# A change to a kernel

A Trainium2 kernel in raw Bass. Each change is traced through the code before it is run; then its result is given, and at the end why.

## The inputs

From the reference program:

~~~python
kernel_name = 'mk_decoder_postln_d2_seqx_r8_4d0361'
~~~

The reference program's inputs, by name, type and shape:

~~~text
x: float32 [4, 256, 128]
ctx_1024: float32 [4, 256, 128]
L0_attn_Wq: float32 [128, 1024]
L0_attn_bq: float32 [1024]
L0_attn_Wk: float32 [128, 1024]
L0_attn_bk: float32 [1024]
L0_attn_Wv: float32 [128, 1024]
L0_attn_bv: float32 [1024]
L0_attn_Wo: float32 [1024, 128]
L0_attn_bo: float32 [128]
L0_xattn_Wq: float32 [128, 1024]
L0_xattn_Wkv: float32 [128, 2048]
L0_xattn_Wo: float32 [1024, 128]
L0_xattn_null_kv: float32 [2, 64]
L0_xattn_q_scale: float32 [64]
L0_xattn_k_scale: float32 [64]
L0_xattn_ln_in_g: float32 [128]
L0_xattn_ln_in_b: float32 [128]
L0_xattn_ln_ctx_g: float32 [128]
L0_xattn_ln_ctx_b: float32 [128]
L0_xattn_ln_out_g: float32 [128]
L0_xattn_ln_out_b: float32 [128]
L0_ffn_ln1_g: float32 [128]
L0_ffn_ln1_b: float32 [128]
L0_ffn_ln2_g: float32 [128]
L0_ffn_ln2_b: float32 [128]
L0_ffn_Wq: float32 [128, 128]
L0_ffn_bq: float32 [128]
L0_ffn_Wk: float32 [128, 128]
L0_ffn_bk: float32 [128]
L0_ffn_Wv: float32 [128, 128]
L0_ffn_bv: float32 [128]
L0_ffn_Wp: float32 [128, 128]
L0_ffn_bp: float32 [128]
L0_ffn_gate_W: float32 [128, 8]
L0_ffn_gate_b: float32 [8]
L0_ffn_exp_W1: float32 [8, 128, 512]
L0_ffn_exp_b1: float32 [8, 512]
L0_ffn_exp_W2: float32 [8, 512, 128]
L0_ffn_exp_b2: float32 [8, 128]
L1_attn_Wq: float32 [128, 128]
L1_attn_bq: float32 [128]
L1_attn_Wk: float32 [128, 128]
L1_attn_bk: float32 [128]
L1_attn_Wv: float32 [128, 128]
L1_attn_bv: float32 [128]
L1_ffn_w1_w: float32 [512, 128]
L1_ffn_w1_s: float32 [512]
L1_ffn_w2_w: float32 [512, 128]
L1_ffn_w2_s: float32 [512]
L1_ffn_h1_w: float32 [512, 512]
L1_ffn_h1_s: float32 [512]
L1_ffn_h2_w: float32 [512, 512]
L1_ffn_h2_s: float32 [512]
L1_ffn_w3_w: float32 [128, 512]
L1_ffn_w3_s: float32 [128]
~~~

## The kernel

This version passes the check below. Parts that the changes do not touch are left out, as marked.

~~~python
from contextlib import ExitStack
import concourse.bass as bass
from concourse import mybir
F32 = mybir.dt.float32
BF16 = mybir.dt.bfloat16
I32 = mybir.dt.int32
U32 = mybir.dt.uint32
ALU = mybir.AluOpType
ACT = mybir.ActivationFunctionType
AX = mybir.AxisListType
B, S, D = 4, 256, 128
P = 128
NC = B * S // P
CB = S // P
H, A = 16, 64
PAIRS = H // 2
HD = D // H
E, FF = 8, 4 * D
FILL = [1, 1, 1, 1, 2, 3, 2]
ARENA = 40000
FC = FF // P
LN_EPS = 1e-5
NORM_EPS = 1e-12
MASKED = 1e30
COLS = {}
# ... lines 26 to 30 left out
NCOLS = sum(w for _, w in COLS.values())
ROWS = {}
# ... lines 33 to 35 left out
NROWS = sum(w for _, w in ROWS.values())
class Chain:
    def __init__(self, eng, sem):
        self.eng, self.sem, self.n = eng, sem, 0
    def done(self, ins):
        self.n += 1
        ins.then_inc(self.sem, 1)
    def mark(self, ins):
        self.done(ins)
        return self.n
    def after(self, mark):
        self.eng.wait_ge(self.sem, mark)
    def step(self, ins):
        self.done(ins)
        self.eng.wait_ge(self.sem, self.n)
def decoder(nc, t):
    ctx = ExitStack()
    with ctx:
        def sb(name, shape, dt=F32):
            return ctx.enter_context(nc.sbuf_tensor(name, shape, dt))
        def sem(name):
            return ctx.enter_context(nc.semaphore(name))
        RING = 4
        ring = ctx.enter_context(nc.psum_tensor("ring", [P, RING, 512], F32))
        ptb = ctx.enter_context(nc.psum_tensor("ptb", [P, CB, 512], F32))
        obank = ctx.enter_context(nc.psum_tensor("obank", [P, 512], F32))
        misc = ctx.enter_context(nc.psum_tensor("misc", [P, 512], F32))
        x_res = sb("x_res", [P, NC, D])
        ctx_tok = sb("ctx_tok", [P, NC, D])
        cols = sb("cols", [P, NCOLS])
        rows = sb("rows", [P, NROWS])
        ident = sb("ident", [P, P])
        CONSTS = [-0.5, LN_EPS, float(A) ** 0.5, -float(A) ** 0.5]
        const = sb("const", [P, len(CONSTS), 64])
        C_wq, C_wk, C_wv, C_wp = [sb("C_w" + n, [P, D]) for n in "qkvp"]
        M_gw, M_b2 = sb("M_gw", [P, E]), sb("M_b2", [E, D])
        hmask, gmask = sb("hmask", [P, H]), sb("gmask", [P, H // 4])
        causal, identb = sb("causal", [P, P], BF16), sb("identb", [P, P], BF16)
        half = const[:, 0, :]
        def col(name, i=0, lo=0, hi=P):
            o = COLS[name][0] + i
            return cols[lo:hi, o:o + 1]
        def row(name):
            o, w = ROWS[name]
            return rows[:, o:o + w]
        def rowb(name, n):
            return row(name).unsqueeze(1).broadcast_to([P, n, ROWS[name][1]])
        st = sb("st", [P, NC, 6])
        mv = sb("mv", [P, NC, 2])
        veps = sb("veps", [P, NC])
        rstd = sb("rstd", [P, NC])
        xn_all = sb("xn_all", [P, NC * P])
        hat = sb("hat", [P, NC, D])
        y = sb("y", [P, CB, D])
        y2, xhat = sb("y2", [P, CB, D]), sb("xhat", [P, CB, D])
        scrap = sb("scrap", [P, 1])
        topi, iot, iof = sb("topi", [P, NC, E], U32), sb("iot", [P, E], I32), sb("iof", [P, E])
        arena = sb("arena", [P, ARENA])
        taken = [0]
        def take(shape):
            lo, n = taken[0], 1
            for d in shape[1:]:
                n *= d
            taken[0] += n
            assert taken[0] <= ARENA
            names = "abcd"[:len(shape) - 1]
            return arena[0:shape[0], lo:lo + n].rearrange(f"p ({' '.join(names)}) -> p {' '.join(names)}",
                                                          **dict(zip(names, shape[1:])))
# ... lines 104 to 131 left out
        def ln_stats(ch, src, n):
            for i in range(n):
                ins = nc.vector.bn_stats(st[:, i, :], src(i))
            ch.step(ins)
            for i in range(n):
                ins = nc.vector.bn_aggr(mv[:, i, :], st[:, i, :])
            return ins
        def ln_power(ch, n):
            ch.step(nc.gpsimd.tensor_tensor(veps[:, 0:n], mv[:, 0:n, 1], const[:, 1, 0:n], ALU.add))
            return nc.gpsimd.tensor_tensor(rstd[:, 0:n], veps[:, 0:n], half[:, 0:n], ALU.pow)
        TL = 3
        NP = 2 * B * PAIRS
        STEPS = NP + 2 * TL + 8
# ... lines 145 to 180 left out
        def nulls(b, q):
            o = 4 * PAIRS + 4 * q
            return ssn[:, b % 2, o:o + 4].rearrange("p (c h) -> p c h", c=CB)
# ... lines 184 to 195 left out
        wide_dve, wide_pool = sem("wide_dve"), sem("wide_pool")
        def pool_ln(pool, ch, n, dst, src):
            i = n % 2
            pool.wait_ge(var_ready, n + 1)
            ch.step(nc.gpsimd.tensor_tensor(lve[:, :], lmv[:, i, :, 1], const[:, 1, 0:CB], ALU.add))
            ch.step(nc.gpsimd.tensor_tensor(lrs[:, i, :], lve[:, :], half[:, 0:CB], ALU.pow))
            for c in range(CB):
                ins = nc.gpsimd.tensor_scalar(dst[:, c, :], src[:, c, :], lmv[:, i, c, 0:1], lrs[:, i, c:c + 1], ALU.subtract, ALU.mult)
            return ins
        G = 4
        NG = H // G
        NGR = B * NG
        CT = 1
        PR = 3
        VW = 32
        RG = P // G
        SW = P + S
        TU = 3
# ... lines 214 to 216 left out
        qTc, kTc = take([P, 2, S]), take([P, 2, S])
        kzn = take([P, 2, G, S])
        vtn = take([P, 2, CB, H, VW])
        oT4 = [take([P, S]) for i in range(2)]
        pr = take([P, PR, G, SW])
        prT = [take([P, G, CB, S]) for i in range(2)]
        oN, oTn = take([P, 2, CB, D]), take([P, 2, S])
        nmax, nrs = take([P, NGR, 8]), take([P, NGR, 8])
        x1 = take([P, 2, CB, D])
        lmv2, lve2, lrs2 = take([P, B, CB, 2]), take([P, B, CB]), take([P, B, CB])
        ARENA_TOP = taken[0]
# ... lines 228 to 237 left out
        FIRST = -3
        C_AT = NP + 2
        CSTEPS = NGR + CT + 6
# ... lines 241 to 261 left out
        def count_narrow(s):
            for e in c_first[s]:
                misc_at[e] = len(misc_at)
            if 0 <= s - CT - 2 < NGR:
                misc_at["tr", s - CT - 2] = len(misc_at)
            for e in c_then[s]:
                misc_at[e] = len(misc_at)
# ... lines 269 to 282 left out
        U = 2 * E
        HT = NC // 2
        HB = B // 2
# ... lines 286 to 295 left out
        before = {e: [] for e in steps + [("end", 0, 0)]}
# ... lines 297 to 313 left out
        ORDER = steps + [("end", 0, 0)]
        fill, n = {}, 0
# ... lines 316 to 318 left out
        FILLED = n
        def ln_chunks(f):
            kind, hf, i = f
            return range(HT * hf + 2 * i, HT * hf + 2 * i + 2) if kind[2:] == "_f" else range(HT * hf, HT * hf + HT)
# ... lines 323 to 339 left out
        def xbank(f):
            return (obank, misc)[x_at[f] % 2]
        taken[0] = 0
        NT = B * (B + 1) // 2
# ... lines 344 to 355 left out
        with nc.Block() as block:
# ... lines 357 to 388 left out
            def _(act):
                act.dma_start(cols[:, :], t["cols"]).then_inc(loadC, 16)
                act.dma_start(A_wk[:, 0:2 * P], t["A_wk"][:, 0:2 * P]).then_inc(load_first, 16)
                act.wait_ge(cst, 3)
                nc.scalar.activation(scrap[:, :], const[:, 0, 0:1], ACT.Exp)
                act.wait_ge(consts_ready, 1)
                def narrow_step(s):
                    for e in c_first[s]:
                        kind, b = e
                        act.wait_ge(misc_done, misc_at[e] + 1)
                        if kind == "QK":
                            if b >= 2:
                                act.wait_ge(kz_pool, 2 * (b - 1))
                            nc.scalar.activation(kTc[:, b % 2, :], misc[:, S:2 * S], ACT.Identity, bias=col("C_bk"))
                            ins = nc.scalar.activation(qTc[:, b % 2, :], misc[:, 0:S], ACT.Identity, bias=col("C_bq"),
                                                       scale=-float(HD) ** -0.5)
                        elif kind == "V":
                            act.wait_ge(c_ones, 1)
                            if b >= 2:
                                act.wait_ge(c_o_done, NG * (b - 1))
                            ins = nc.scalar.copy(vtn[:, b % 2, :, :, 0:HD], misc[:, 0:S].rearrange("p (c h d) -> p c h d", c=CB, d=HD))
                        else:
                            ins = nc.scalar.activation(oTn[:, b % 2, :], misc[:, 0:S], ACT.Identity, bias=col("C_bv"))
                        ins.then_inc(misc_free, 1)
                    if 0 <= s < NGR:
                        if s >= PR:
                            act.wait_ge(c_pt_done, TU * (s - PR + 1))
                        for r in range(G):
                            if r % 2 == 0:
                                act.wait_ge(c_max, 2 * s + r // 2 + 1)
                            nc.scalar.activation(pr[:, s % PR, r, 0:P], ring[:, r, 0:P], ACT.Exp, bias=nmax[:, s, r:r + 1], scale=-1.0)
                            nc.scalar.activation(pr[:, s % PR, r, P:SW], ring[:, r, P:SW], ACT.Exp, bias=nmax[:, s, G + r:G + r + 1],
                                                 scale=-1.0).then_inc(c_ring_free, 1)
                    if CT <= s < NGR + CT:
                        g = s - CT
                        n = TU * g + 2
                        act.wait_ge(c_pt_done, n + 1)
                        if g >= 2:
                            act.wait_ge(c_o_done, g - 1)
                        nc.scalar.copy(prT[g % 2][:, 2:4, :, P:S].rearrange("p h k q -> p (h k) q"),
                                       ptb[:, n % 2, :].rearrange("p (h q) -> p h q", q=P)).then_inc(c_pt_act, 1)
                    if CT < s <= NGR + CT:
                        g = s - CT - 1
                        act.wait_ge(c_o_done, g + 1)
                        if g >= 2:
                            act.wait_ge(misc_done, misc_at["tr", g - 2] + 1)
                        nc.scalar.copy(oT4[g % 2][:, :], obank[:, 0:S]).then_inc(c_o_free, 1)
                def tail_step(step):
                    for f in before[step]:
                        kind, hf, i = f
                        if kind == "gate":
                            act.wait_ge(gap_ready, hf + 1)
                            nc.scalar.activation(e2[:, HT * hf:HT * hf + HT], gap[:, HT * hf:HT * hf + HT], ACT.Exp).then_inc(e2_ready, 1)
                        elif kind == "mix":
                            act.wait_ge(d_arg, hf + 1)
                            t0, t1 = [HB * k * (HB * k + 1) // 2 for k in (hf, hf + 1)]
                            nc.scalar.activation(sc[:, t0:t1, :], sc[:, t0:t1, :], ACT.Exp, scale=float(HD) ** -0.5).then_inc(d_exp, 1)
                        elif kind == "gate1":
                            act.wait_ge(x_done, x_at[f] + 1)
# ... lines 448 to 452 left out
                    if kind == "mid":
                        if u >= 2:
                            act.wait_ge(out_done, u - 1)
                        for hc in range(FC):
                            n = t_ring_at["mid", u, hc]
                            act.wait_ge(t_ring_done, n + 1)
                            nc.scalar.activation(mid[u % 2][:, hc, :], ring[:, n % RING, :], ACT.Gelu, bias=M_b1[:, u % E, hc:hc + 1])\
                                .then_inc(t_ring_free, 1)
                    elif kind == "gated":
                        n = t_ring_at["gated", u, i, 0]
                        act.wait_ge(t_ring_done, n + 1)
                        nc.scalar.activation(f_a[:, u, i, :], ring[:, n % RING, :], ACT.Silu, scale=col("F_s1", i)).then_inc(silu_ready, 1)
                    elif kind in ("hid1", "hid2"):
                        n = t_ring_at[kind, u, i]
                        dst, s = (f_b, "F_h1") if kind == "hid1" else (f_a, "F_h2")
                        act.wait_ge(t_ring_done, n + 1)
                        nc.scalar.activation(dst[:, u, i, :], ring[:, n % RING, :], ACT.Gelu, scale=col(s, i)).then_inc(t_ring_free, 1)
                for s in range(STEPS):
                    if s - 1 in ssq_at and ssq_at[s - 1][1] == 3:
                        b = ssq_at[s - 1][0]
                        act.wait_ge(o_done, s - TL - 1)
                        nc.scalar.copy(ssn[:, b % 2, :], obank[:, S:S + 8 * PAIRS]).then_inc(ssn_ready, 1)
                    if TL + 2 <= s < NP + TL + 2:
                        g = s - TL - 2
                        bb, q = g // PAIRS, g % PAIRS
                        act.wait_ge(o_done, g + 1)
                        if bb >= 2 and q == 0:
                            act.wait_ge(misc_done, misc_at["out", bb - 2, CB - 1] + 1)
                        if bb < B:
                            nc.scalar.activation(oT[bb % 2][:, q, :], obank[:, 0:S], ACT.Identity, bias=col("A_bv", q)).then_inc(o_free, 1)
                        else:
                            nc.scalar.copy(oT[bb % 2][:, q, :], obank[:, 0:S]).then_inc(o_free, 1)
                    if s < NP:
# ... lines 486 to 489 left out
                        if s < B * PAIRS:
                            nc.scalar.activation(qT[s % 2][:, :], misc[:, 0:S], ACT.Identity, bias=col("A_bq", q), scale=-float(A) ** -0.5)
                            ins = nc.scalar.activation(kT[s % 2][:, :], misc[:, S:2 * S], ACT.Identity, bias=col("A_bk", q))
                        else:
# ... lines 494 to 515 left out
                    for e in ring_extras[s]:
# ... lines 517 to 531 left out
                        elif kind == "Q":
# ... lines 533 to 537 left out
                            nc.scalar.activation(qsq[:, 2 * r:2 * r + 2, :], a, ACT.Square)
                            nc.scalar.activation(qT_all[b % 2][:, 2 * r:2 * r + 2, :], a, ACT.Copy, scale=nqk[:, 0:1]).then_inc(ring_free, 1)
                    if s - C_AT >= FIRST:
                        narrow_step(s - C_AT)
# ... lines 542 to 548 left out
            def _(pe):
                def ring_bank(key):
                    n = ring_at[key]
                    if n >= RING:
                        pe.wait_ge(ring_free, n - RING + 1)
                    return ring[:, n % RING, :]
                def misc_bank(key):
                    if misc_at[key]:
                        pe.wait_ge(misc_free, misc_at[key])
                pe.wait_ge(load_first, 48)
                def t_bank(key):
                    n = t_ring_at[key]
                    if n >= RING:
                        pe.wait_ge(t_ring_free, n - RING + 1)
                    else:
                        pe.wait_ge(c_ring_free, G * NGR)
                    return ring[:, n % RING, :]
                def narrow_tiles(g, u):
                    n = TU * g + u
                    if u == 0:
                        pe.wait_ge(c_ring_free, G * (g + 1))
                    if g == 0 and u < 2:
                        pe.wait_ge(pt_free, CB * NP)
                    elif u == 1:
# ... lines 573 to 575 left out
                    for k in range(4):
                        r, lo = (k, 0) if u == 0 else (2 * (u - 1) + k // 2, P + k % 2 * P)
                        ins = nc.tensor.transpose(ptb[:, n % 2, k * P:(k + 1) * P], pr[:, g % PR, r, lo:lo + P], ident[:, :])
                    ins.then_inc(c_pt_done, 1)
                def narrow_extra(e, s):
                    kind, b = e
                    if misc_at[e]:
                        pe.wait_ge(misc_free, misc_at[e])
                    xb = xn_all[:, b * S:(b + 1) * S]
                    if s == FIRST:
                        pe.wait_ge(loadN, 96)
                    if kind == "QK":
                        nc.tensor.matmul(misc[:, 0:S], C_wq[:, :], xb, start=True, stop=True)
                        ins = nc.tensor.matmul(misc[:, S:2 * S], C_wk[:, :], xb, start=True, stop=True)
                    for c in range(CB):
                        xc = xn_all[:, b * S + c * P:b * S + (c + 1) * P]
                        out = misc[:, c * P:(c + 1) * P]
                        if kind == "V":
                            ins = nc.tensor.matmul(out, xc, C_wv[:, :], start=True, stop=True)
                        elif kind == "OT":
                            if c == 0:
                                pe.wait_ge(misc_free, misc_at["tr", NG * (b + 1) - 1] + 1)
                            ins = nc.tensor.transpose(out, oN[:, b % 2, c, :], ident[:, :])
                        elif kind == "OUT":
                            if c == 0:
                                pe.wait_ge(misc_free, misc_at["OT", b] + 1)
                            ins = nc.tensor.matmul(out, oTn[:, b % 2, c * P:(c + 1) * P], C_wp[:, :], start=True, stop=True)
                        elif kind == "X2":
                            if c == 0:
                                pe.wait_ge(c_xhat, b + 1)
                            ins = nc.tensor.transpose(out, hat[:, CB * b + c, :], ident[:, :])
                        elif kind == "GATE":
                            if c == 0:
                                pe.wait_ge(misc_free, misc_at["X2", b] + 1)
                            ins = nc.tensor.matmul(misc[:, c * E:(c + 1) * E], xc, M_gw[:, :], start=True, stop=True)
                    ins.then_inc(misc_done, 1)
                def narrow_step(s):
                    if 0 <= s < NGR:
                        b, q = s // NG, s % NG
                        pe.wait_ge(kz_pool, 2 * b + q // 2 + 1)
                        if s == 0:
                            pe.wait_ge(ring_free, len(ring_at))
                        for c, cols_c in enumerate((slice(0, P), slice(P, SW))):
                            for r in range(G):
                                if s >= 1 and c == 0:
                                    pe.wait_ge(c_ring_free, G * (s - 1) + r + 1)
                                lanes = slice(RG * r, RG * (r + 1))
                                nc.tensor.matmul(ring[:, r, cols_c], qTc[lanes, b % 2, c * P:(c + 1) * P], kzn[lanes, b % 2, q, 0:(c + 1) * P],
                                                 start=c == 0, stop=c == 1, skip_group_check=True)
                        for r in range(G):
                            nc.tensor.matmul(ring[:, r, :].rearrange("p (x k) -> p x k", k=P)[:, 0:3:2, :], identb[:, :],
                                             causal[:, :].unsqueeze(1).broadcast_to([P, 2, P]), start=False, stop=True,
                                             skip_group_check=True).then_inc(c_ring_done, 1)
                    for e in c_first[s]:
                        narrow_extra(e, s)
                    if CT < s <= NGR + CT:
                        g = s - CT - 1
                        b, q = g // NG, g % NG
                        pe.wait_ge(c_pt_free, 2 * (g + 1))
                        pe.wait_ge(c_pt_act, g + 1)
                        pe.wait_ge(misc_free, misc_at["V", b] + 1)
                        pe.wait_ge(c_ones, 1)
                        if g >= 1:
                            pe.wait_ge(c_o_free, g)
                        else:
                            pe.wait_ge(o_free, NP)
                        for kc in range(CB):
                            for j in range(G):
                                ins = nc.tensor.matmul(obank[VW * j:VW * j + VW, kc * P:S], vtn[:, b % 2, kc, G * j + q, :],
                                                       prT[g % 2][:, j, kc, kc * P:S], start=kc == 0, stop=True, skip_group_check=True)
                        ins.then_inc(c_o_done, 1)
                    if 0 <= s - CT - 2 < NGR:
                        g = s - CT - 2
                        pe.wait_ge(c_o_free, g + 1)
                        pe.wait_ge(misc_free, misc_at["tr", g])
                        for c in range(CB):
                            ins = nc.tensor.transpose(misc[:, c * P:(c + 1) * P], oT4[g % 2][:, c * P:(c + 1) * P], ident[:, :])
                        ins.then_inc(misc_done, 1)
                    if CT <= s < NGR + CT:
                        narrow_tiles(s - CT, 0)
                        narrow_tiles(s - CT, 1)
                    for e in c_then[s]:
                        narrow_extra(e, s)
                    if CT <= s < NGR + CT:
                        narrow_tiles(s - CT, 2)
                def tail_step(step):
                    for f in before[step]:
# ... lines 663 to 675 left out
                        elif kind == "b2":
                            pe.wait_ge(x_free, x_at["wT", hf, 0] + 1)
                            for j in range(HT):
                                ins = nc.tensor.matmul(bank[:, j * P:(j + 1) * P], wT[:, (HT * hf + j) * P:(HT * hf + j + 1) * P], M_b2[:, :],
                                                       start=True, stop=True)
                        elif kind in ("T_c", "T_d", "T_e"):
                            n = hat_at["ln" + kind[1:], hf, 0]
# ... lines 683 to 685 left out
                        elif kind == "proj":
# ... lines 687 to 689 left out
                            j = HT * hf + i
                            ins = nc.tensor.matmul(bank[:, 0:3 * D], xn_all[:, j * P:(j + 1) * P], D_w[:, :], start=True, stop=True)
                        elif kind == "gate1":
                            b = HB * hf + i
                            pe.wait_ge(x_free, x_at["T_d", hf, 0] + 1)
                            for c in range(CB):
                                ins = nc.tensor.matmul(bank[:, c * S:(c + 1) * S], ctxT[:, b, c * P:(c + 1) * P], xn_all[:, b * S:(b + 1) * S],
                                                       start=True, stop=True)
                        elif kind == "gate2":
                            pe.wait_ge(h_ready, HB * (hf + 1))
# ... lines 700 to 706 left out
                    if kind == "mid":
                        e, hf = u % E, u // E
                        pe.wait_ge(loadE[e], 48)
                        for hc in range(FC):
                            nc.tensor.matmul(t_bank(("mid", u, hc)), M_w1[:, e, hc * P:(hc + 1) * P], xn_all[:, hf * 512:(hf + 1) * 512],
                                             start=True, stop=True).then_inc(t_ring_done, 1)
                    elif kind == "out":
                        pe.wait_ge(t_ring_free, t_ring_at["mid", u, FC - 1] + 1)
# ... lines 715 to 724 left out
                    elif kind == "gated":
# ... lines 726 to 728 left out
                        for w, weights in enumerate((F_w1, F_w2)):
                            nc.tensor.matmul(t_bank(("gated", hf, i, w)), weights[:, i * P:(i + 1) * P], xn_all[:, hf * 512:(hf + 1) * 512],
                                             start=True, stop=True).then_inc(t_ring_done, 1)
                    elif kind in ("hid1", "hid2"):
                        hf = u
# ... lines 734 to 756 left out
                for s in range(STEPS):
# ... lines 758 to 866 left out
                    for e in ring_extras[s]:
                        kind, b, r = e
                        c, hf = r // 2, r % 2
                        if kind == "V":
# ... lines 871 to 873 left out
                            w = A_wv[:, hf * 512:(hf + 1) * 512] if b < B else B_wkv[:, H * A + hf * 512:H * A + (hf + 1) * 512]
                            nc.tensor.matmul(ring_bank(e), src, w, start=True, stop=True).then_inc(ring_done, 1)
                        elif kind == "K":
                            pe.wait_ge(loadW["B_wkv"], 16)
# ... lines 878 to 880 left out
                            nc.tensor.matmul(ring_bank(e), cn_all[:, j * P:(j + 1) * P], B_wkv[:, hf * 512:(hf + 1) * 512], start=True,
                                             stop=True).then_inc(ring_done, 1)
                        elif kind == "Q":
                            pe.wait_ge(loadW["B_wq"], 16)
# ... lines 885 to 900 left out
            def _(dve):
# ... lines 902 to 908 left out
                def ln_begin(src):
                    i = lns[0] % 2
                    for c in range(CB):
                        ins = nc.vector.bn_stats(lst[:, c, :], src[:, c, :])
                    ch.step(ins)
                    for c in range(CB):
                        ins = nc.vector.bn_aggr(lmv[:, i, c, :], lst[:, c, :])
                    ins.then_inc(var_ready, 1)
                    lns[0] += 1
                c_ch = Chain(dve, c_dve_steps)
                t_ch = Chain(dve, t_dve)
                def gate(hf):
                    js = slice(HT * hf, HT * hf + HT)
                    for j in range(HT * hf, HT * hf + HT):
                        ins = nc.vector.max(top[:, j, :], logits[:, j, :])
# ... lines 924 to 933 left out
                    dve.wait_ge(iot_ready, 2)
                    for k, dst in enumerate([wa, wb]):
                        t_ch.step(nc.vector.tensor_tensor(dst[:, js, :], iof[:, :].unsqueeze(1).broadcast_to([P, HT, E]),
                                                        topf[:, js, k:k + 1].broadcast_to([P, HT, E]), ALU.is_equal))
                        t_ch.step(nc.vector.tensor_tensor(dst[:, js, :], dst[:, js, :], w01[:, js, k:k + 1].broadcast_to([P, HT, E]), ALU.mult))
                    nc.vector.tensor_tensor(wts[:, js, :], wa[:, js, :], wb[:, js, :], ALU.add).then_inc(wts_ready, 1)
                    dve.wait_ge(wts_ready, hf + 1)
                def half_begin(f):
                    for j in ln_chunks(f):
                        ins = nc.vector.bn_stats(st[:, j, :], x_res[:, j, :])
                    t_ch.step(ins)
                    for j in ln_chunks(f):
                        ins = nc.vector.bn_aggr(mv[:, j, :], st[:, j, :])
                    ins.then_inc(t_var, 1)
                def half_end(f):
                    dve.wait_ge(t_rstd, ln_at["ln" + f[0][2:], f[1], f[2]] + 1)
                    for j in ln_chunks(f):
                        nc.vector.tensor_scalar(x_res[:, j, :], x_res[:, j, :], mv[:, j, 0:1], rstd[:, j:j + 1], ALU.subtract, ALU.mult)\
                            .then_inc(t_hat, 1)
                def scores(hf):
                    for i in range(HB * hf, HB * hf + HB):
                        t0 = i * (i + 1) // 2
                        s3 = sc[:, t0:t0 + i + 1, :]
                        q = qkv[:, i, :, 0:D].unsqueeze(1).broadcast_to([P, i + 1, CB, D])
                        t_ch.step(nc.vector.tensor_tensor(prod[:, 0:i + 1, :, :], qkv[:, 0:i + 1, :, D:2 * D], q, ALU.mult))
                        t_ch.step(nc.vector.tensor_reduce(s3, prod[:, 0:i + 1, :, :].rearrange("p j c (h d) -> p j (c h) d", d=HD), AX.X, ALU.add))
                        t_ch.step(nc.vector.tensor_reduce(smax[:, i, :], s3.rearrange("p j x -> p x j"), AX.X, ALU.max))
                        ins = nc.vector.tensor_tensor(s3, s3, smax[:, i, :].unsqueeze(1).broadcast_to([P, i + 1, CB * H]), ALU.subtract)
                    ins.then_inc(d_arg, 1)
                def mix(hf):
                    dve.wait_ge(d_exp, hf + 1)
                    i0, i1 = HB * hf, HB * hf + HB
                    for i in range(i0, i1):
                        t0 = i * (i + 1) // 2
                        ins = nc.vector.tensor_reduce(ssum[:, i, :], sc[:, t0:t0 + i + 1, :].rearrange("p j x -> p x j"), AX.X, ALU.add)
                    t_ch.step(ins)
                    ss = ssum[:, i0:i1, :]
                    t_ch.step(nc.vector.tensor_scalar(ss, ss, 1.0, None, ALU.add))
                    t_ch.step(nc.vector.reciprocal(ss, ss))
                    for i in range(i0, i1):
                        t0 = i * (i + 1) // 2
                        for c in range(CB):
                            pb = sc[:, t0:t0 + i + 1, c * H:(c + 1) * H].unsqueeze(3).broadcast_to([P, i + 1, H, HD])
                            ins = nc.vector.tensor_tensor(prod[:, 0:i + 1, c, :].rearrange("p j (h d) -> p j h d", d=HD),
                                                          qkv[:, 0:i + 1, c, 2 * D:3 * D].rearrange("p j (h d) -> p j h d", d=HD), pb, ALU.mult)
                        t_ch.step(ins)
                        t_ch.step(nc.vector.tensor_reduce(att[:, i, :], prod[:, 0:i + 1, :, :].rearrange("p j c d -> p (c d) j"), AX.X, ALU.add))
                    a3 = att[:, i0:i1, :].rearrange("p i (x d) -> p (i x) d", d=HD)
                    t_ch.step(nc.vector.tensor_tensor(a3, a3, ss.rearrange("p i x -> p (i x)").unsqueeze(2).broadcast_to([P, HB * CB * H, HD]),
                                                    ALU.mult))
                    xh = x_res[:, HT * hf:HT * hf + HT, :]
                    t_ch.step(nc.vector.tensor_tensor(xh, att[:, i0:i1, :].rearrange("p i (c d) -> p (i c) d", c=CB), xh, ALU.add))
                def narrow_step(s):
                    if 0 <= s < NGR:
                        for r in (0, 2):
                            dve.wait_ge(c_ring_done, G * s + r + 2)
                            nc.vector.tensor_reduce(nmax[:, s, r:r + 2], ring[:, r:r + 2, 0:P], AX.X, ALU.min)
                            nc.vector.tensor_reduce(nmax[:, s, G + r:G + r + 2], ring[:, r:r + 2, P:SW], AX.X, ALU.min).then_inc(c_max, 1)
                    if 0 <= s - CT - 2 < NGR:
                        g = s - CT - 2
                        b, q = g // NG, g % NG
                        prod4 = misc[:, 0:S].rearrange("p (c h v) -> p c h v", c=CB, v=VW)
                        rs = nrs[:, g, :].rearrange("p (c h) -> p c h", c=CB)
                        dve.wait_ge(misc_done, misc_at["tr", g] + 1)
                        c_ch.step(nc.vector.reciprocal(rs, prod4[:, :, :, HD]))
                        if b >= 2 and q == 0:
                            dve.wait_ge(misc_done, misc_at["OT", b - 2] + 1)
                        nc.vector.tensor_tensor(oN[:, b % 2, :, :].rearrange("p c (h j d) -> p c h j d", j=G, d=HD)[:, :, :, q, :],
                                                prod4[:, :, :, 0:HD], rs.unsqueeze(3).broadcast_to([P, CB, G, HD]), ALU.mult)\
                            .then_inc(misc_free, 1)
                    if CT <= s < NGR + CT:
                        g = s - CT
                        if g >= 2:
                            dve.wait_ge(c_o_done, g - 1)
                        for u, dst in enumerate((prT[g % 2][:, :, 0, 0:P], prT[g % 2][:, 0:2, :, P:S].rearrange("p h k q -> p (h k) q"))):
                            n = TU * g + u
                            dve.wait_ge(c_pt_done, n + 1)
                            nc.vector.tensor_copy(dst, ptb[:, n % 2, :].rearrange("p (h q) -> p h q", q=P)).then_inc(c_pt_free, 1)
                    for kind, b in c_dve[s]:
                        dve.wait_ge(c_rstd, b + 1)
                        for c in range(CB):
                            ins = nc.vector.tensor_scalar(hat[:, CB * b + c, :], x1[:, b % 2, c, :], lmv2[:, b, c, 0:1], lrs2[:, b, c:c + 1],
                                                          ALU.subtract, ALU.mult)
                        ins.then_inc(c_xhat, 1)
                    for e in c_then[s]:
                        kind, b = e
                        dve.wait_ge(misc_done, misc_at[e] + 1)
                        xb = x_res[:, CB * b:CB * b + CB, :]
                        if kind == "OUT":
                            nc.vector.tensor_tensor(y[:, :, :], misc[:, 0:CB * D].rearrange("p (c d) -> p c d", c=CB),
                                                    rowb("C_bp", CB), ALU.add).then_inc(misc_free, 1)
                            dve.wait_ge(misc_free, misc_at[e] + 1)
                            c_ch.step(nc.vector.tensor_tensor(x1[:, b % 2, :, :], y[:, :, :], xb, ALU.add))
                            nc.vector.tensor_tensor(xb, x1[:, b % 2, :, :], xb, ALU.add)
                            for c in range(CB):
                                ins = nc.vector.bn_stats(st[:, c, :], x1[:, b % 2, c, :])
                            c_ch.step(ins)
                            for c in range(CB):
                                ins = nc.vector.bn_aggr(lmv2[:, b, c, :], st[:, c, :])
                            ins.then_inc(c_var, 1)
                        elif kind == "X2":
                            nc.vector.tensor_scalar(xn_all[:, b * S:(b + 1) * S], misc[:, 0:S], col("C_ln2_g"), col("C_ln2_b"), ALU.mult,
                                                    ALU.add).then_inc(misc_free, 1)
                        elif kind == "GATE":
                            nc.vector.tensor_tensor(logits[:, CB * b:CB * b + CB, :], misc[:, 0:CB * E].rearrange("p (c e) -> p c e", c=CB),
                                                    rowb("M_gb", CB), ALU.add).then_inc(misc_free, 1)
                def tail_step(step):
# ... lines 1041 to 1095 left out
                    elif kind == "gated":
# ... lines 1097 to 1099 left out
                        a = f_a[:, u, i, :]
                        nc.vector.scalar_tensor_tensor(a, ring[:, n % RING, :], col("F_s2", i), a, ALU.mult, ALU.mult).then_inc(t_ring_free, 2)
                for s in range(STEPS):
                    if TL < s <= NP + TL:
# ... lines 1104 to 1141 left out
                    def normalise(k):
                        if norm:
                            a = probs[g % 4][:, k // 2, k % 2, :]
                            ins = nc.vector.tensor_scalar(a, a, rsum[:, i, q, k // 2, k % 2:k % 2 + 1], None, ALU.mult)
                            if k == 3:
                                ins.then_inc(norm_done, 1)
# ... lines 1148 to 1193 left out
                    for e in dve_extras[s]:
# ... lines 1195 to 1199 left out
                        elif kind == "null_value":
# ... lines 1201 to 1203 left out
                            nc.vector.tensor_copy(flat[0:A, 0:n:H + 2], col("B_nv", 0, 0, A).broadcast_to([A, PAIRS]))
                            nc.vector.tensor_copy(flat[A:P, 1:1 + n:H + 2], col("B_nv", 0, A, P).broadcast_to([A, PAIRS])).then_inc(consts_ready, 1)
                            nc.vector.tensor_scalar(col("C_bq"), col("C_bq"), -float(HD) ** -0.5, None, ALU.mult)
                            nc.vector.scalar_tensor_tensor(nqk[:, :], col("B_qs"), -1.0, col("B_ks"), ALU.mult, ALU.mult)
                        elif kind == "null_key":
                            ch.step(nc.vector.tensor_tensor(nkr[:, :], row("B_nk"), row("B_nk"), ALU.mult))
                            ch.step(nc.vector.tensor_reduce(nks[:, :], nkr[:, :], AX.X, ALU.add))
                            nc.vector.tensor_scalar(nks[:, :], nks[:, :], NORM_EPS ** 2, None, ALU.max).then_inc(null_ss, 1)
                            dve.wait_ge(null_pow, 1)
# ... lines 1213 to 1216 left out
                            ch.step(nc.vector.tensor_tensor(wtmp, B_wq[:, :].rearrange("p (h a) -> p h a", a=A),
                                                            nkr[:, :].unsqueeze(1).broadcast_to([P, H, A]), ALU.mult))
                            nc.vector.tensor_reduce(wnull[:, :], wtmp, AX.X, ALU.add).then_inc(null_ready, 1)
                        elif kind == "ksum":
                            dve.wait_ge(ring_free, ring_at["K", b, 3] + 1)
                            ch.step(nc.vector.tensor_reduce(kss[:, :], ksq[:, :, :], AX.X, ALU.add))
                            nc.vector.tensor_scalar(kss[:, :], kss[:, :], NORM_EPS ** 2, None, ALU.max).then_inc(ksum_ready, 1)
                        elif kind == "qsum":
# ... lines 1225 to 1240 left out
                for s in range(STEPS - C_AT, CSTEPS):
                    narrow_step(s)
                    for step in fill.get(s, []):
                        tail_step(step)
                for step in ORDER[FILLED:]:
                    tail_step(step)
            @block.gpsimd
            def _(pool):
                nc.gpsimd.memset(ident[:, :], 0.0).then_inc(cst, 1)
                pool.wait_ge(cst, 1)
                nc.gpsimd.affine_select(out=ident[:, :], in_=ident[:, :], compare_op=ALU.not_equal, fill=1.0,
                                        base=0, pattern=[[-1, P]], channel_multiplier=1).then_inc(cst, 1)
                for k, value in enumerate(CONSTS):
                    nc.gpsimd.memset(const[:, k, :], value).then_inc(cst, 1)
                pool.wait_ge(cst, 2 + len(CONSTS))
                ch = Chain(pool, wide_pool)
                pool.wait_ge(loadA, 48)
                nc.gpsimd.tensor_tensor(x_res[:, :, :], x_res[:, :, :], rowb("A_bo", NC), ALU.add).then_inc(bo_added, 1)
                pool.wait_ge(cstat, 1)
                ch.step(ln_power(ch, NC))
                for i in range(NC):
                    nc.gpsimd.tensor_scalar(hat[:, i, :], ctx_tok[:, i, :], mv[:, i, 0:1], rstd[:, i:i + 1], ALU.subtract, ALU.mult)\
                        .then_inc(chat, 1)
                pool.wait_ge(null_ss, 1)
                nc.gpsimd.tensor_tensor(nks[:, :], nks[:, :], half[:, 0:1], ALU.pow).then_inc(null_pow, 1)
                ch.step(nc.gpsimd.memset(hmask[:, :], 1.0))
                ch.step(nc.gpsimd.affine_select(out=hmask[:, :], in_=hmask[:, :], compare_op=ALU.is_ge, fill=0.0,
                                                base=0, pattern=[[-HD, H]], channel_multiplier=1))
                ch.step(nc.gpsimd.affine_select(out=hmask[:, :], in_=hmask[:, :], compare_op=ALU.is_ge, fill=0.0,
                                                base=HD - 1, pattern=[[HD, H]], channel_multiplier=-1))
                ch.step(nc.gpsimd.tensor_tensor(gmask[:, :], hmask[:, 0:G], hmask[:, G:2 * G], ALU.add))
                ch.step(nc.gpsimd.tensor_tensor(gmask[:, :], gmask[:, :], hmask[:, 2 * G:3 * G], ALU.add))
                ch.step(nc.gpsimd.tensor_tensor(gmask[:, :], gmask[:, :], hmask[:, 3 * G:4 * G], ALU.add))
                ch.step(nc.gpsimd.memset(causal[:, :], 0.0))
                nc.gpsimd.affine_select(out=causal[:, :], in_=causal[:, :], compare_op=ALU.is_ge, fill=MASKED,
                                        base=0, pattern=[[-1, P]], channel_multiplier=1)
                nc.gpsimd.tensor_copy(identb[:, :], ident[:, :])
                lns = 0
                c_ch = Chain(pool, c_pool_steps)
                nc.gpsimd.iota(iot[:, :], [[1, E]], 0, 0).then_inc(iot_ready, 1)
                pool.wait_ge(iot_ready, 1)
                nc.gpsimd.tensor_copy(iof[:, :], iot[:, :]).then_inc(iot_ready, 1)
                t_ch = Chain(pool, t_pool)
                def narrow_step(s):
                    if s == FIRST:
                        c_ch.step(nc.gpsimd.memset(vtn[:, :, :, :, HD:], 0.0))
                        nc.gpsimd.memset(vtn[:, :, :, :, HD], 1.0).then_inc(c_ones, 1)
                    if -1 <= s < NGR - 1 and (s + 1) % NG == 0:
                        b = (s + 1) // NG
                        pool.wait_ge(misc_free, misc_at["QK", b] + 1)
                        if b >= 2:
                            pool.wait_ge(c_ring_done, G * NG * (b - 1))
                        for j in (0, 2):
                            nc.gpsimd.tensor_tensor(kzn[:, b % 2, j:j + 2, :], kTc[:, b % 2, :].unsqueeze(1).broadcast_to([P, 2, S]),
                                                    gmask[:, j:j + 2].unsqueeze(2).broadcast_to([P, 2, S]), ALU.mult).then_inc(kz_pool, 1)
                    for kind, b in c_then[s]:
                        if kind == "OUT":
                            pool.wait_ge(c_var, b + 1)
                            c_ch.step(nc.gpsimd.tensor_tensor(lve2[:, b, :], lmv2[:, b, :, 1], const[:, 1, 0:CB], ALU.add))
                            nc.gpsimd.tensor_tensor(lrs2[:, b, :], lve2[:, b, :], half[:, 0:CB], ALU.pow).then_inc(c_rstd, 1)
                def tail_step(step):
                    for f in before[step]:
                        if f in ln_at:
                            j, n = ln_chunks(f)[0], len(ln_chunks(f))
                            pool.wait_ge(t_var, ln_at[f] + 1)
                            t_ch.step(nc.gpsimd.tensor_tensor(veps[:, j:j + n], mv[:, j:j + n, 1], const[:, 1, 0:n], ALU.add))
                            nc.gpsimd.tensor_tensor(rstd[:, j:j + n], veps[:, j:j + n], half[:, 0:n], ALU.pow).then_inc(t_rstd, 1)
                for s in range(STEPS):
                    for kind, b, r in misc_extras[s]:
                        if kind == "out" and r == CB - 1:
                            xb = x_res[:, CB * (b % B):CB * (b % B) + CB, :]
                            if b < B:
                                pool_ln(pool, ch, lns, xb, y).then_inc(normed, 1)
                            else:
                                ch.step(pool_ln(pool, ch, lns, y2, y))
                                ch.step(nc.gpsimd.tensor_tensor(y2[:, :, :], y2[:, :, :], rowb("B_out_g", CB), ALU.mult))
                                ch.step(nc.gpsimd.tensor_tensor(y2[:, :, :], y2[:, :, :], rowb("B_out_b", CB), ALU.add))
                                nc.gpsimd.tensor_tensor(y[:, :, :], y2[:, :, :], xb, ALU.add).then_inc(normed, 1)
                            lns += 1
                    for kind, b in dve_extras[s]:
                        if kind == "ksum":
                            pool.wait_ge(ksum_ready, b + 1)
                            ch.step(nc.gpsimd.tensor_tensor(krn[:, :], kss[:, :], half[:, 0:CB * H], ALU.pow))
                        elif kind == "qsum":
                            def flat(x):
                                return x[:, b % 2, :, :, :].rearrange("p a c h -> p (a c h)")
                            pool.wait_ge(qsum_ready, b + 1)
                            ch.step(nc.gpsimd.tensor_tensor(rqt[:, :], rqt[:, :], half[:, 0:4 * PAIRS], ALU.pow))
                            nc.gpsimd.tensor_tensor(flat(prq), rqt[:, :], const[:, 2, 0:4 * PAIRS], ALU.mult)
                            ch.step(nc.gpsimd.tensor_tensor(flat(nrq), rqt[:, :], const[:, 3, 0:4 * PAIRS], ALU.mult))
                            nc.gpsimd.tensor_tensor(flat(snr), flat(nrq), ssn[:, b % 2, 4 * PAIRS:], ALU.mult).then_inc(rq_ready, 1)
                        if kind in ("xnorm", "cnorm", "norm2"):
                            xb = x_res[:, CB * (b % B):CB * (b % B) + CB, :]
                            if kind == "norm2":
                                pool_ln(pool, ch, lns, xb, y).then_inc(normed, 1)
                            else:
                                pool_ln(pool, ch, lns, xhat, xb).then_inc(xhat_ready if kind == "xnorm" else c_hat_ready, 1)
                            lns += 1
                    for kind, b, r in pool_extras[s]:
                        n = CB * H // 4
                        k3 = ktok[b % 2][:, :, :].rearrange("p c (h a) -> p (c h) a", a=A)[:, n * r:n * r + n, :]
                        nc.gpsimd.tensor_tensor(k3, k3, krn[:, n * r:n * r + n].unsqueeze(2).broadcast_to([P, n, A]), ALU.mult)\
                            .then_inc(khat_ready, 1)
                    if s - C_AT >= FIRST:
                        narrow_step(s - C_AT)
                for s in range(STEPS - C_AT, CSTEPS):
                    narrow_step(s)
                    for step in fill.get(s, []):
                        tail_step(step)
                for step in ORDER[FILLED:]:
# ... lines 1351 to 1392 left out
def kernel(**inputs):
# ... lines 1394 to 1399 left out
    for name, a in layout(inputs).items():
        arrays[f"in_{name}_dram"] = a
        t[name] = nc.dram_tensor(f"in_{name}_dram", a.shape, _mybir.dt.from_np(a.dtype), kind="ExternalInput").ap()
    t["out"] = nc.dram_tensor("out_0_dram", (B * S, D), _mybir.dt.float32, kind="ExternalOutput").ap()
# ... lines 1404 to 1407 left out
~~~

## The check

Each version is built for the chip and then run in the instruction-level simulator with its race detector on. The run must end, and the outputs must be finite and agree with the reference within bounds. A version can fail by a data race, a semaphore race, a deadlock, NaN or inf, wrong values, a read of memory that it has not written, or a refusal by the build. The simulator fills memory that was never written with NaN and refuses most reads of bytes that still belong to an earlier tile. The race detector takes semaphore waits and drains, with what follows from them, as order. Queue order serves between TensorE's matmuls and transposes, except in the row-tile case below; on another engine it does not order a compute instruction's write after an earlier compute instruction's read, whatever the distance. It also counts as data races, when nothing orders them, two engines on one PSUM bank and 32-partition quadrant, reads included; two matmuls from different row tiles of one tiling mode into one bank and quadrant; and two Pool instructions in which different Q7 cores both read or both write the same 16 partitions, the cores being counted from each operand's start partition. A wait on an engine's compute instruction covers its earlier compute instructions. Most reads of SBUF or PSUM bytes last written under another tensor's name are refused, padding included.

## Change 1, to the kernel above

~~~diff
--- before.py
+++ after.py
@@ -70,7 +70,7 @@
         C_wq, C_wk, C_wv, C_wp = [sb("C_w" + n, [P, D]) for n in "qkvp"]
         M_gw, M_b2 = sb("M_gw", [P, E]), sb("M_b2", [E, D])
         hmask, gmask = sb("hmask", [P, H]), sb("gmask", [P, H // 4])
-        causal, identb = sb("causal", [P, P], BF16), sb("identb", [P, P], BF16)
+        causal, identb = sb("causal", [P, P + S], BF16), sb("identb", [P, P], BF16)
         half = const[:, 0, :]
         def col(name, i=0, lo=0, hi=P):
             o = COLS[name][0] + i
@@ -615,17 +615,17 @@
                         pe.wait_ge(kz_pool, 2 * b + q // 2 + 1)
                         if s == 0:
                             pe.wait_ge(ring_free, len(ring_at))
+                        for r in range(G):
+                            if s >= 1:
+                                pe.wait_ge(c_ring_free, G * (s - 1) + r + 1)
+                            nc.tensor.matmul(ring[:, r, 0:SW], identb[:, :], causal[:, :], start=True, stop=False, skip_group_check=True)
                         for c, cols_c in enumerate((slice(0, P), slice(P, SW))):
                             for r in range(G):
-                                if s >= 1 and c == 0:
-                                    pe.wait_ge(c_ring_free, G * (s - 1) + r + 1)
                                 lanes = slice(RG * r, RG * (r + 1))
-                                nc.tensor.matmul(ring[:, r, cols_c], qTc[lanes, b % 2, c * P:(c + 1) * P], kzn[lanes, b % 2, q, 0:(c + 1) * P],
-                                                 start=c == 0, stop=c == 1, skip_group_check=True)
-                        for r in range(G):
-                            nc.tensor.matmul(ring[:, r, :].rearrange("p (x k) -> p x k", k=P)[:, 0:3:2, :], identb[:, :],
-                                             causal[:, :].unsqueeze(1).broadcast_to([P, 2, P]), start=False, stop=True,
-                                             skip_group_check=True).then_inc(c_ring_done, 1)
+                                ins = nc.tensor.matmul(ring[:, r, cols_c], qTc[lanes, b % 2, c * P:(c + 1) * P], kzn[lanes, b % 2, q, 0:(c + 1) * P],
+                                                       start=False, stop=True, skip_group_check=True)
+                                if c:
+                                    ins.then_inc(c_ring_done, 1)
                     for e in c_first[s]:
                         narrow_extra(e, s)
                     if CT < s <= NGR + CT:
@@ -1272,8 +1272,9 @@
                 ch.step(nc.gpsimd.tensor_tensor(gmask[:, :], gmask[:, :], hmask[:, 2 * G:3 * G], ALU.add))
                 ch.step(nc.gpsimd.tensor_tensor(gmask[:, :], gmask[:, :], hmask[:, 3 * G:4 * G], ALU.add))
                 ch.step(nc.gpsimd.memset(causal[:, :], 0.0))
-                nc.gpsimd.affine_select(out=causal[:, :], in_=causal[:, :], compare_op=ALU.is_ge, fill=MASKED,
-                                        base=0, pattern=[[-1, P]], channel_multiplier=1)
+                for k in (0, 2):
+                    nc.gpsimd.affine_select(out=causal[:, k * P:(k + 1) * P], in_=causal[:, k * P:(k + 1) * P], compare_op=ALU.is_ge, fill=MASKED,
+                                            base=0, pattern=[[-1, P]], channel_multiplier=1)
                 nc.gpsimd.tensor_copy(identb[:, :], ident[:, :])
                 lns = 0
                 c_ch = Chain(pool, c_pool_steps)
~~~

### Trace

1. The diff, in order.
- `causal` grows from `[P, P]` to `[P, P + S]` in bf16, from 256 to 768 bytes per partition.
- PE `narrow_step`: a mask matmul over `ring[:, r, 0:SW]` with `start=True, stop=False` now comes first. The four `c_ring_free` waits move in front of it.
- PE `narrow_step`: the score matmuls become `start=False, stop=True`. The c = 1 ones carry `c_ring_done`, and the trailing strided mask matmul goes.
- Pool: the single `affine_select` becomes two, over columns 0:128 and 256:384 of `causal`.

2. Shapes. P + S = 128 + 256 = 384, and SW = P + S = 384. `ring[:, r, 0:SW]` is 384 fp32, 1536 bytes, inside the 2 KiB bank r. The moving operand `causal[:, :]` is [128, 384] and the stationary `identb` is [128, 128], both bf16, so output [128, 384] matches. The SBUF growth is 512 bytes; the full total cannot be formed since the widths of `cols` and `rows` are in left-out lines.

3. Does the mask land in the right columns? The old view split 512 columns into four blocks and took `0:3:2`, blocks 0 and 2. Now `memset(causal[:, :], 0.0)` zeroes all 384 columns, and k = 0 and k = 2 fill columns 0:128 and 256:384. Each keeps zero where p - j >= 0 and puts 1e30 where j > p. Columns 0:128 are query chunk 0 against keys 0:128. Columns 128:384 are chunk 1 against keys 0:256, whose diagonal block is 256:384. Identity transposed times `causal` gives `causal[q, k]`. The values agree with the old placement, and block 1 adds zero.

4. Are the Pool writes ordered and legal? The memset is a `ch.step`, so a wait stands between it and both selects. The selects touch disjoint columns, start at partition 0 and work in place, so each Q7 core keeps its own partitions. `identb` is copied from `ident`, completed under the `cst` wait. Nothing overlaps.

5. Does PE see the finished `causal` and `identb`? At s = 0, `pe.wait_ge(kz_pool, 2 * b + q // 2 + 1)` is a wait for 1 and still precedes the new loop. Pool's first `kz_pool` increment is issued in its `narrow_step(-1)`, after the selects and the copy, and a wait on that engine's instruction covers earlier ones. All 384 columns are written under the name `causal` by then.

6. Accumulation state. Take s = 0, r = 2. The mask matmul with `start=True` spans 128 output partitions. By the Trainium skill's PSUM page it clears the bits of that bank over all four quadrants, then writes and sets bits on columns 0:384. Score c = 0 adds K = 32 lanes 64:96 onto columns 0:128, and c = 1 adds onto 128:384. Every score column has its bit set, so it adds to either 0 or 1e30. There is no second `start=True` in the bank to clear it. The same holds at s = 7 and at s = NGR - 1 = 15. Each column gets a closing `stop=True`, and the checks on groups are skipped explicitly.

7. Could the seed lose information? At an allowed key, 0 + score is the score. At a masked key, 1e30 + score rounds to about 1e30, as before in the other order. DVE takes a min, and ACT computes exp(nmax - value), which is 0 for 1e30. The diagonal is never masked, so the min is finite. No NaN arises.

8. Reuse of ring banks. At s = 1, mask r waits for `c_ring_free` >= r + 1; at s = 7 for 24 + r + 1; at s = 15 for 56 + r + 1. The increment sits on ACT's second exp of bank r, which comes after its first. ACT itself waited `c_max` >= 2s + r // 2 + 1, which follows DVE's two mins of that bank pair. Hence the mask write into bank r is behind both readers. Score matmuls come after all four waits. At s = 0 the wait `ring_free, len(ring_at)` also precedes the first mask, so the wide users of the ring remain covered.

9. Do different row tiles meet in one bank? Score r uses `lanes = slice(32r, 32r+32)` and writes only bank r, in both c passes. The mask uses all 128 rows, which is another tiling mode, and its rows include row group r. Thus the conflict between row tiles of one mode does not occur: bank 0 gets full-array, then row tile 0 twice; bank 3 gets full-array, then row tile 3 twice.

10. Does `c_ring_done` still mean what its readers need? It rises four times per step, by c = 1, r = 0..3. At s = 0 DVE waits 2 and 4; at s = 7, 30 and 32; at s = 15, 62 and 64. Count 4s + 2 follows c = 1 of banks 0 and 1, with c = 0 and the masks issued earlier. While DVE reads banks 0 and 1, only banks 2 and 3 are still written.

11. Can increments from differing row tiles swap, so that count 4s + 2 comes from r = 0 and r = 2? The Trainium skill's TensorE page says matmuls in concurrent tiles start and end in program order, and that an increment on the last one is sound. The check also lets a wait cover earlier instructions of the engine. The count therefore identifies r = 0 and r = 1.

12. Other waits on the moved increment. Pool's overwrite of `kzn[:, b % 2]` at b = 2 waits `c_ring_done` >= 4 * 4 * 1 = 16. The sixteenth increment is s = 3, c = 1, r = 3, the last read of batch 0's `kzn`. At b = 3 it is 32, the end of s = 7. The old value came one mask matmul later, but that matmul never read `kzn`. `qTc` reads keep their place before `c_first` extras on PE, whose `misc_done` gates the ACT rewrite.

13. Other users of `causal`. The printed lines use it only in the narrow scores. The wide PE score section is left out; whether it takes `causal[:, :]` at the old width is not shown, and no fault is inferred.

14. Weighing. No printed line yields a fault. The riskiest new access is DVE's min over ring banks 0 and 1, now released by row-tiled score matmuls. `dve.wait_ge(c_ring_done, G * s + r + 2)` with in-order matmul completion closes it. The forecast is a pass, with residual doubt over increments from row tiles and the unseen wide section.

Verdict before the run: it passes the check (chance of passing: 87 in 100).

### Result

The version passed the check.

## Why change 1 passed

A near version failed with a data race:

~~~text
PsumBankConflict: PSUM bank conflict (core 0): DVE READ(ring) and the earlier PE WRITE(ring) both use PSUM bank 0, partitions 0-31, and nothing orders them: the earlier instruction is PE instruction #1465 and engine DVE is only synchronized with PE instructions through #1464.
Prior Instruction I-3970 :  PE Matmult out=[dt.float32@ring_set+128:[[2048, 128], [1, 256]]] in=[dt.float32@arena_set+1024:[[40000, 32], [1, 256]], dt.float32@arena_set+128:[[40000, 32], [1, 128]]] start_tensor_calc=False stop_tensor_calc=True tile_size=(32, 128) tile_position=(0, 0) 
[cut]
~~~

From that version to this one (the hunks that bear on the fault; one other is left out):

~~~diff
--- before.py
+++ after.py
@@ -414,12 +414,10 @@
                         if s >= PR:
                             act.wait_ge(c_pt_done, TU * (s - PR + 1))
-                        for r0 in (0, 2):
-                            for c, cols_c in enumerate((slice(0, P), slice(P, SW))):
-                                act.wait_ge(c_max, 4 * s + r0 + c + 1)
-                                for r in (r0, r0 + 1):
-                                    k = G * c + r
-                                    ins = nc.scalar.activation(pr[:, s % PR, r, cols_c], ring[:, r, cols_c], ACT.Exp, bias=nmax[:, s, k:k + 1], scale=-1.0)
-                                    if c:
-                                        ins.then_inc(c_ring_free, 1)
+                        for r in range(G):
+                            if r % 2 == 0:
+                                act.wait_ge(c_max, 2 * s + r // 2 + 1)
+                            nc.scalar.activation(pr[:, s % PR, r, 0:P], ring[:, r, 0:P], ACT.Exp, bias=nmax[:, s, r:r + 1], scale=-1.0)
+                            nc.scalar.activation(pr[:, s % PR, r, P:SW], ring[:, r, P:SW], ACT.Exp, bias=nmax[:, s, G + r:G + r + 1],
+                                                 scale=-1.0).then_inc(c_ring_free, 1)
                     if CT <= s < NGR + CT:
                         g = s - CT
@@ -627,5 +625,6 @@
                                 ins = nc.tensor.matmul(ring[:, r, cols_c], qTc[lanes, b % 2, c * P:(c + 1) * P], kzn[lanes, b % 2, q, 0:(c + 1) * P],
                                                        start=False, stop=True, skip_group_check=True)
-                            ins.then_inc(c_ring_done, 1)
+                                if c:
+                                    ins.then_inc(c_ring_done, 1)
                     for e in c_first[s]:
                         narrow_extra(e, s)
@@ -988,7 +987,6 @@
                     if 0 <= s < NGR:
                         for r in (0, 2):
-                            dve.wait_ge(c_ring_done, 2 * s + 1)
-                            nc.vector.tensor_reduce(nmax[:, s, r:r + 2], ring[:, r:r + 2, 0:P], AX.X, ALU.min).then_inc(c_max, 1)
-                            dve.wait_ge(c_ring_done, 2 * s + 2)
+                            dve.wait_ge(c_ring_done, G * s + r + 2)
+                            nc.vector.tensor_reduce(nmax[:, s, r:r + 2], ring[:, r:r + 2, 0:P], AX.X, ALU.min)
                             nc.vector.tensor_reduce(nmax[:, s, G + r:G + r + 2], ring[:, r:r + 2, P:SW], AX.X, ALU.min).then_inc(c_max, 1)
                     if 0 <= s - CT - 2 < NGR:
~~~

The weak place is when DVE may read a ring bank. Bank `r` now gets three PE writes per step: mask, scores c = 0, scores c = 1. The last is the c = 1 score. `if c:` puts `c_ring_done` on exactly those four matmuls, and DVE waits `G * s + r + 2`. At s = 0 count 2 means banks 0 and 1 are finished, and PE then writes only banks 2 and 3.

The near version incremented once after each c pass, and DVE took `ring[:, r:r + 2, 0:P]` at `2 * s + 1`. PE was then still issuing c = 1. The message names that matmul: `ring_set+128`, 256 columns, `tile_position=(0, 0)`, PE #1465, with DVE synchronized only through #1464. Columns differ, but bank 0, partitions 0-31, is shared.

ACT likely had the same fault there: `c_max` at `4 * s + r0 + c + 1` released its c = 0 exps after the first min, beside PE's c = 1 writes and DVE's second min (not run). Now `c_max` follows both mins of a bank pair.

The deciding rule, from the message and the Trainium skill's PSUM page, is that two engines on one bank and quadrant need an order whatever the columns, reads included. Before the change, the increment on each bank's closing mask matmul gave it.

The trace in hindsight. Step 10 decided it, with step 8 covering ACT and step 11 the meaning of the count. Step 12 has one false number: "The old value came one mask matmul later". The old sixteenth increment sat on the r = 3 mask, four mask matmuls after the last score; none reads `kzn`, so the finding stands. The counts 30 and 32, 62 and 64, 24 + r + 1 and 56 + r + 1 recount correctly. Step 13 rested on left-out lines, step 2 left the SBUF total unformed, and step 14 kept a doubt over row-tile increments; the pass settles all three for the checker. For the chip, the in-order completion of matmuls rests on the Trainium skill's TensorE page.

To carry over. When PSUM accumulation is reordered and its semaphore increment moves, check that each reader's count follows the last write into the whole bank and quadrant, not just into the columns it reads, and that a second reading engine waits for the first.
